# A change to a kernel

A Trainium2 kernel in raw Bass. Each change is traced through the code before it is run; then its result is given, and at the end why.

## The inputs

From the reference program:

~~~python
kernel_name = 'mk_xattn_ffn_d1_seqx_r8_18c863'
~~~

The reference program's inputs, by name, type and shape:

~~~text
x: float32 [8, 128, 512]
ctx_4096: float32 [8, 128, 512]
mask_1x1xSxS2_bk0: bool [1, 1, 128, 128]
L0_xattn_Wq: float32 [512, 4096]
L0_xattn_Wk: float32 [512, 1024]
L0_xattn_Wv: float32 [512, 1024]
L0_xattn_Wo: float32 [4096, 512]
L0_ffn_w1: float32 [1376, 512]
L0_ffn_w2: float32 [1376, 512]
L0_ffn_w3: float32 [512, 1376]
~~~

## The kernel

This version passes the check below. Parts that the changes do not touch are left out, as marked.

~~~python
import numpy as np
import concourse.bass as bass
import concourse.mybir as mybir
B, S, D = 8, 128, 512
TOK = B * S
KT = D // 128
NKV, G, DH = 8, 4, 128
NQ = NKV * G
HID = 1376
# ... lines 10 to 16 stand in the diff
EPS = 1e-5
# ... lines 18 to 21 left out
def nf4_constants():
# ... lines 23 to 25 left out
    for i in range(15):
        d = np.float32(code[i + 1] - code[i])
        for c in (d, np.nextafter(d, np.float32(9)), np.nextafter(d, np.float32(-9))):
            if np.float32(code[i] + c) == code[i + 1]:
                steps.append(float(c))
# ... lines 31 to 37 stand in the diff
    BOUNDS, STEPS = nf4_constants()
    ctx = ExitStack()
    with ctx:
        def sem(name):
            return ctx.enter_context(nc.semaphore(name))
        def sb(name, shape, dt=f32, where=ctx):
            return where.enter_context(nc.sbuf_tensor(name, shape, dt))
        y = sb("y", [128, B, D])
# ... lines 46 to 53 stand in the diff
        bnd = sb("bnd", [128, 15])
        mv = sb("mv", [128, B, 2])
        veps = sb("veps", [128, B])
        half_neg = sb("half_neg", [128, B])
        guess = sb("guess", [128, B])
        corr = sb("corr", [128, B])
        rstd = sb("rstd", [128, B])
# ... lines 61 to 69 stand in the diff
        with ExitStack() as start:
            early = sb("early", [128, 8, 512], f32, start)
        with ExitStack() as down:
            w3h = sb("w3h", [128, HT, D], f32r, down)
        xh = sb("xh", [128, KT, TOK], f32r)
        xl = sb("xl", [128, KT, TOK], f32r)
        with ExitStack() as ffn:
            hh = sb("hh", [128, HT, TOK], f32r, ffn)
            hl = sb("hl", [128, HT, TOK], f32r, ffn)
            with ExitStack() as down:
                w3l = sb("w3l", [128, HT, D], f32r, down)
# ... lines 81 to 85 left out
        vcur = sb("vcur", [128, B, DH + 1])
# ... lines 87 to 92 stand in the diff
        wqh = sb("wqh", [128, G, KT, 128], f32r)
        wql = sb("wql", [128, G, KT, 128], f32r)
# ... lines 95 to 123 left out
        ks_d = nc.dram_tensor("ks_scratch", (NKV, 2, 128, 512), f32, kind="Internal").ap()
# ... lines 125 to 137 stand in the diff
        piece_hi, piece_lo, piece_lo_dve = sem("piece_hi"), sem("piece_lo"), sem("piece_lo_dve")
        k_out = [sem(f"k_out{i}") for i in range(8)]
        v_out = [sem(f"v_out{i}") for i in range(4)]
        k_in = [sem("k_in0"), sem("k_in1")]
        v_in = [sem("v_in0"), sem("v_in1")]
        nf_in, nf_max, nf_norm, nf_above = sem("nf_in"), sem("nf_max"), sem("nf_norm"), sem("nf_above")
        nf_acc, nf_scaled, nf_out = sem("nf_acc"), sem("nf_scaled"), sem("nf_out")
# ... lines 145 to 147 left out
        proj_done, cs_done, roped = sem("proj_done"), sem("cs_done"), sem("roped")
        swapped = [sem("swapped0"), sem("swapped1")]
        vproj_done, v_copied = sem("vproj_done"), sem("v_copied")
        logits_done, tanh_done, exp_done, weights_done = (sem("logits_done"), sem("tanh_done"), sem("exp_done"),
                                                          sem("weights_done"))
# ... lines 153 to 159 stand in the diff
        down_done, final_done, stored = sem("down_done"), sem("final_done"), sem("stored")
        block = ctx.enter_context(nc.Block())
        def wait(eng, what, value):
            if not isinstance(value, int) or value > 0:
                eng.wait_ge(what, value)
        NSTEP = NKV * B
        NUNIT = NKV * 2 * G
# ... lines 167 to 169 left out
        NK = 16
# ... lines 171 to 173 left out
        def nf_bufs(c):
            if c == 0:
                return nfv, nfa
            if c > NKV:
# ... lines 178 to 184 stand in the diff
            if n <= WO0:
                early_pool = len([m for m in range(n) if m in FIRST_POOL])
                wait(eng, piece_lo, early_pool)
# ... lines 188 to 205 left out
        STAGED = 20
        UNITS = [(0, 0), (1, 0), (0, 1), (1, 1)] + [(t, half) for t in range(2, HT) for half in range(2)]
# ... lines 208 to 211 left out
        def first_query(v):
# ... lines 213 to 238 stand in the diff
        def _(sp):
            def piece(n, src, slot):
# ... lines 241 to 253 left out
            def nf_load(c):
                if c == 1:
                    sp.wait_ge(nf_above, 15)
                else:
                    sp.wait_ge(nf_out, nf_stored(c - 2))
# ... lines 259 to 275 stand in the diff
                part = products(ru, slot)
                sp.dma_start(sw[0:64, slot, :], part[64:128, 1, :]).then_inc(swapped[slot], 16)
                sp.dma_start(sw[64:128, slot, :], part[0:64, 1, :]).then_inc(swapped[slot], 16)
# ... lines 279 to 292 left out
            sp.dma_start(mt8[:, :], mask_t).then_inc(mask_in, 16)
            for n in range(5, 16):
                first_piece(n)
# ... lines 296 to 309 stand in the diff
                if v == 8:
                    for i in range(8):
                        wait(sp, k_out[i], 32)
# ... lines 313 to 330 left out
            def head(kv):
                last = kv == NKV - 1
                for b in range(B):
# ... lines 334 to 338 left out
                    if b == 4 and not last:
                        wait(sp, av_done, j)
                        sp.dma_start(vcur[:, 0:4, 0:DH], vs_d[kv + 1, 0]).then_inc(v_in[0], 16)
                    query_swap(j + AHEAD)
# ... lines 343 to 365 stand in the diff
            sp.dma_start(vcur[:, 4:8, 0:DH], vs_d[0, 1]).then_inc(v_in[1], 16)
# ... lines 367 to 401 stand in the diff
                wait(sp, final_done, i + 1)
                sp.dma_start(out_d[b], y[:, b, :]).then_inc(stored, 16)
            wait(sp, stored, 16 * B)
        @block.tensor
        def _(pe):
# ... lines 407 to 413 left out
            def transpose4(out, src, p=128):
                for i in range(4):
                    last = nc.tensor.transpose(out[0:p, i * 128:(i + 1) * 128], src(i), tab[:, 2, :])
                return last
# ... lines 418 to 428 left out
            def out_unit(j):
                kv, b = j // B, j % B
                if b == 0:
# ... lines 432 to 437 stand in the diff
                    ah, al = ath[:, slot, g * 128:(g + 1) * 128], atl[:, slot, g * 128:(g + 1) * 128]
# ... lines 439 to 442 left out
            def first_transposes(i):
                pe.wait_ge(xn_done, i + 1)
                wait(pe, xt_lo, i)
                if i == 0:
# ... lines 447 to 452 stand in the diff
            for u in range(NK):
                half, kv = u // 8, u % 8
                wait(pe, cs_done, u - 1)
# ... lines 456 to 478 left out
                if u == 1:
                    pe.wait_ge(masks, 1)
                    pe.wait_ge(consts, 1)
                    nc.tensor.matmul(trp[:, 0:S], ones[:, :], maskf[:, :], start=True, stop=True)\
# ... lines 483 to 488 stand in the diff
                    pe.wait_ge(roped, NK + 8 * kv + 4 * h + 4)
                    pe.wait_ge(k_in[h], 16 * kv + 16)
                wait(pe, weights_done, j)
                nc.tensor.matmul(lgp[:, :], kcur[:, h, s * 128:(s + 1) * 128],
                                 qT[:, h, :, s * 128:(s + 1) * 128], start=True, stop=True).then_inc(logits_done, 1)
            for v in range(16):
# ... lines 495 to 497 left out
                wait(pe, v_copied, v - 1)
                bs = slice(b * 128, (b + 1) * 128)
                three(prj2[v % 2][:, :], [(cth[:, k, bs], ctl[:, k, bs], wch[c][:, k, :], wcl[c][:, k, :])
# ... lines 501 to 506 stand in the diff
                    if v == 15:
# ... lines 508 to 520 left out
            def head(kv):
                last = kv == NKV - 1
                for b in range(B):
# ... lines 524 to 529 left out
                    if j + 3 < NSTEP:
# ... lines 531 to 560 stand in the diff
                    pe.wait_ge(xt_lo, B + b - 1)
# ... lines 562 to 568 left out
            def hidden(n, w):
                t, half = UNITS[n]
                cs = slice(half * 512, (half + 1) * 512)
                if w == 0:
                    pe.wait_ge(wt_lo, 2 * t + 2)
                    if n in (0, 2):
                        pe.wait_ge(xt_lo, B + 4 * (half + 1))
                    wait(pe, h_done, n - 1)
                return three((prj, prj2)[w][n % 2][:, :],
# ... lines 578 to 584 stand in the diff
            pe.wait_ge(y_done, NSTEP - 1)
            hidden(0, 1).then_inc(gate_done, 1)
            hidden(1, 0)
            token_transposes(6)
# ... lines 589 to 609 stand in the diff
                p = 128 if n < HT - 1 else HLAST
                ah, al = hh[0:p, n, b * 128:(b + 1) * 128], hl[0:p, n, b * 128:(b + 1) * 128]
                nc.tensor.matmul(o, ah, w3h[0:p, n, :], start=n == 0, stop=False)
                nc.tensor.matmul(o, ah, w3l[0:p, n, :], start=False, stop=False)
# ... lines 614 to 620 stand in the diff
                for b in (0, 2, 4, 5, 1, 3, 6):
                    if n == 0 and b == 1:
# ... lines 623 to 635 stand in the diff
            last.then_inc(down_done, 1)
        @block.scalar
        def _(act):
# ... lines 639 to 673 left out
            def first_token_hi(i):
                act.wait_ge(xt_done, i + 1)
                nc.scalar.activation(xh[:, :, i * 128:(i + 1) * 128],
                                     trp[:, :].rearrange("p (k t) -> p k t", k=KT), ACT.Copy).then_inc(xt_hi, 1)
            def key_swap(u):
                act.wait_ge(proj_done, u + 1)
# ... lines 680 to 689 stand in the diff
                    act.dma_start(y[:, :, :], x_d.rearrange("b s d -> s b d")).then_inc(x_in, 16)
                if u == 4:
                    act.dma_start(nfv[:, :], nf_d[:, 0:CH]).then_inc(nf_in, 16)
# ... lines 693 to 697 left out
            for v in range(16):
                act.wait_ge(vproj_done, v + 1)
                wait(act, v_out[v % 4], 16 * (v // 4))
# ... lines 701 to 706 stand in the diff
                    nf_above_bound(0, i)
# ... lines 708 to 722 left out
            def head(kv):
                last = kv == NKV - 1
                for b in range(B):
# ... lines 726 to 734 left out
                    if j + 2 < 8 * NKV - 8:
# ... lines 736 to 741 stand in the diff
                        weight_hi(2)
                    if last and b in (4, 6):
                        token_hi(b - 4)
                        token_hi(b - 3)
# ... lines 746 to 756 stand in the diff
                                     xt_bank(b).rearrange("p (k t) -> p k t", k=KT), ACT.Copy).then_inc(xt_hi, 1)
# ... lines 758 to 761 left out
            def hidden_hi(n):
                t, half = UNITS[n]
                act.wait_ge(h_done, n + 1)
                nc.scalar.activation(hh[:, t, half * 512:(half + 1) * 512], hf[:, n % 2, :], ACT.Copy).then_inc(h_hi, 1)
# ... lines 766 to 776 stand in the diff
            weights(1)
# ... lines 778 to 807 left out
        @block.vector
# ... lines 809 to 829 stand in the diff
                if i == 0:
# ... lines 831 to 919 left out
            for u in range(NK):
# ... lines 921 to 932 left out
                if u in (4, 5, 6):
                    for b in range(2 * u - 8, 2 * u - 6):
# ... lines 935 to 940 stand in the diff
                    normalise(0, nrm)
# ... lines 942 to 944 left out
            def mask(j):
                dve.wait_ge(exp_done, j + 1)
                wait(dve, av_done, j - 1)
                nc.vector.tensor_tensor(eb[:, j % 2, :].rearrange("p (g t) -> p g t", g=G),
# ... lines 949 to 955 stand in the diff
                if 1 <= v < 5:
# ... lines 957 to 968 stand in the diff
                    .then_inc(y_done, 1)
# ... lines 970 to 973 left out
            def head(kv):
                last = kv == NKV - 1
                for b in range(B):
# ... lines 977 to 983 left out
                    nc.vector.tensor_tensor(atl[:, j % 4, :], trp[:, :], as_f32(ath[:, j % 4, :]),
                                            ALU.subtract).then_inc(at_lo, 1)
                    if j + 1 < NSTEP:
                        sums(j + 1)
# ... lines 988 to 995 stand in the diff
                    if u < NUNIT:
                        rope_parts(NK + u, u % 2, csq[:, :, :])
# ... lines 998 to 1020 left out
                    if last and b == 6:
                        dve.wait_ge(y_done, NSTEP - 2)
                        ln_moments(3, range(4, 6))
# ... lines 1024 to 1030 stand in the diff
            rope_parts(NK + AHEAD - 1, (AHEAD - 1) % 2, csq[:, :, :])
            mask(2)
# ... lines 1033 to 1049 left out
            def w3_low(n):
                m = 2 * HT + n
                p = 128 if n < HT - 1 else HLAST
                dve.wait_ge(wt_hi, m + 1)
                if n < 2:
# ... lines 1055 to 1063 stand in the diff
                if n == 1:
# ... lines 1065 to 1071 left out
                    w3_low(n - 2 * HT + 2)
# ... lines 1073 to 1080 stand in the diff
                w3_low(n)
                for c, i in nf_adds(NSTEP + 2 * HT + n - 2):
# ... lines 1083 to 1088 left out
        def _(pool):
# ... lines 1090 to 1107 left out
            def first_low(n):
                pool.wait_ge(piece_hi, n + 1)
                hi, lo = parts(n)
                nc.gpsimd.tensor_tensor(lo, source(n)[0], hi.bitcast(f32), ALU.subtract).then_inc(piece_lo, 1)
            def power(k, tokens):
# ... lines 1113 to 1128 stand in the diff
                    pool.wait_ge(k_out[u - 8], 16)
# ... lines 1130 to 1160 left out
            def head(kv):
# ... lines 1162 to 1168 stand in the diff
                    if j + 2 < 8 * NKV - 8:
# ... lines 1170 to 1175 stand in the diff
                head(kv)
            power(4, range(6, B))
            for n, (t, half) in enumerate(UNITS):
                cs = slice(half * 512, (half + 1) * 512)
# ... lines 1180 to 1186 stand in the diff
            nf_rescale(NKV + 3)
def kernel(x, ctx_4096, mask_1x1xSxS2_bk0, L0_xattn_Wq, L0_xattn_Wk, L0_xattn_Wv, L0_xattn_Wo,
# ... lines 1189 to 1194 left out
    wk = np.asarray(L0_xattn_Wk).reshape(KT, 128, NKV, 128).transpose(2, 1, 0, 3).reshape(8, 128, 512)
    wv = np.asarray(L0_xattn_Wv).reshape(KT, 128, 2, 512).transpose(2, 0, 1, 3).reshape(8, 128, 512)
# ... lines 1197 to 1217 stand in the diff
    build(nc, *args, out)
    r = run_bass_kernel_spmd(nc, [arrays], core_ids=[0])
    return r.results[0]["out"]
~~~

## The check

Each version is built for the chip and then run in the instruction-level simulator with its race detector on. The run must end, and the outputs must be finite and agree with the reference within bounds. A version can fail by a data race, a semaphore race, a deadlock, NaN or inf, wrong values, a read of memory that it has not written, or a refusal by the build. The simulator fills memory that was never written with NaN and refuses most reads of bytes that still belong to an earlier tile.

## Change 1, to the kernel above

~~~diff
--- before.py
+++ after.py
@@ -10,7 +10,6 @@
 HT = -(-HID // 128)
 HLAST = HID - 128 * (HT - 1)
 BLK = 64
-W3_RUNS = [[(0, 5), (21, 27)], [(5, 11), (27, 32)], [(11, 16), (32, 38)], [(16, 21), (38, 43)]]
 NFW = 11 * D
 CH = 22 * BLK
 MULT, CAP = 0.08838834764831845, 30.0
@@ -31,7 +30,7 @@
                 break
     assert len(steps) == 15
     return [float(b) for b in bounds], steps
-def build(nc, x_d, ctx_t, wk_d, wv_d, wq_d, wo_d, nf_d, mask_t, table_d, out_d):
+def build(nc, x_d, ctx_t, wk_d, wv_d, wq_d, wo_d, nf_d, nat_d, mask_t, table_d, out_d):
     from contextlib import ExitStack
     f32, f32r, u8 = mybir.dt.float32, mybir.dt.float32r, mybir.dt.uint8
     ALU, ACT, AX = mybir.AluOpType, mybir.ActivationFunctionType, mybir.AxisListType
@@ -46,8 +45,6 @@
         tab = sb("tab", [128, 3, 128])
         mt8 = sb("mt8", [128, S], u8)
         maskf = sb("maskf", [128, S])
-        nomask = sb("nomask", [128, S])
-        keep = sb("keep", [128, S])
         csq = sb("csq", [128, 2, S])
         ones = sb("ones", [128, 128])
         stat = sb("stat", [128, B, 6])
@@ -61,9 +58,12 @@
         nfv = sb("nfv", [128, CH])
         nfa = sb("nfa", [128, CH])
         nfp = sb("nfp", [128, 2, CH], u8)
-        nfm = sb("nfm", [128, 2, CH // BLK])
+        nat = sb("nat", [128, CH])
+        scl = sb("scl", [128, CH])
         nfg = sb("nfg", [128, CH // BLK])
-        nfr = sb("nfr", [128, CH // BLK])
+        tops = sb("tops", [128, 2, CH // BLK])
+        tops3 = sb("tops3", [128, 2, 4 * CH // BLK])
+        rows = sb("rows", [128, 2, 128])
         stage = sb("stage", [128, 4, 512])
         nrm = sb("nrm", [128, 2, D])
         rs = sb("rs", [128, 4])
@@ -87,6 +87,7 @@
         sb("vcur_end", [128, 120])
         sw = sb("sw", [128, 2, 512])
         eb = sb("eb", [128, 2, 512])
+        nomask, keep = eb[:, 0, 0:S], eb[:, 0, S:2 * S]
         qT = sb("qT", [128, 2, G, 512])
         with ExitStack() as ffn:
             nfw = sb("nfw", [128, CH], f32, ffn)
@@ -125,13 +126,14 @@
         vs_d = nc.dram_tensor("vs_scratch", (NKV, 2, 128, B // 2, DH), f32, kind="Internal").ap()
         dq12 = nc.dram_tensor("dq12_scratch", (128, 2 * NFW), f32, kind="Internal").ap()
         dq3 = nc.dram_tensor("dq3_scratch", (128, NFW), f32, kind="Internal").ap()
+        tops_d = nc.dram_tensor("tops_scratch", (8, 4 * CH // BLK // 2, 128), f32, kind="Internal").ap()
+        tops3_d = nc.dram_tensor("tops3_scratch", (2, 4, 4 * CH // 128, 128), f32, kind="Internal").ap()
         prjs = ctx.enter_context(nc.psum_tensor("prjs", [128, 2, 512], f32))
         bank = [ctx.enter_context(nc.psum_tensor(f"bank{i}", [128, 512], f32)) for i in range(3)]
         avp = ctx.enter_context(nc.psum_tensor("avp", [128, 2, 512], f32))
         trp = ctx.enter_context(nc.psum_tensor("trp", [128, 512], f32))
         prj, prj2, lgp = [prjs[:, 0, :], prjs[:, 1, :]], [bank[0], bank[1]], bank[2]
         key_pair = [prjs, avp]
-        trg = [lgp, trp]
         tab_in, mask_in, x_in = sem("tab_in"), sem("mask_in"), sem("x_in")
         piece_in = [sem(f"piece_in{i}") for i in range(4)]
         early_in = [sem(f"early_in{i}") for i in range(8)]
@@ -153,7 +155,9 @@
         av_done, recip_done, an_done = sem("av_done"), sem("recip_done"), sem("an_done")
         at_done, at_hi, at_lo = sem("at_done"), sem("at_hi"), sem("at_lo")
         out_done, y_done = sem("out_done"), sem("y_done")
-        wt_done, wt_hi, wt_lo = sem("wt_done"), sem("wt_hi"), sem("wt_lo")
+        wt_hi, wt_lo = sem("wt_hi"), sem("wt_lo")
+        nat_in, nf_turned, rows_done, rows_out, scale_in = (sem("nat_in"), sem("nf_turned"), sem("rows_done"),
+                                                            sem("rows_out"), sem("scale_in"))
         gate_done, silu_done, h_done, h_hi, h_lo = (sem("gate_done"), sem("silu_done"), sem("h_done"), sem("h_hi"),
                                                     sem("h_lo"))
         mask_step, key_swapped = sem("mask_step"), sem("key_swapped")
@@ -178,7 +182,16 @@
                 return [(nfw, nfa), (nfv, nfy), (nfa, nfv)][c - NKV - 1]
             return NF_BUF[(2 * c - 4) % 3], NF_BUF[(2 * c - 3) % 3]
         def nf_stored(c):
-            return 32 + 16 * c if c <= NKV else 32 * (c - NKV) + 32 + 16 * NKV
+            return 16 * (c + 1)
+        SCALES = [(1, 0), (0, 0), (1, 1)] + ([x for c in range(2, 9) for x in ((1, c), (0, c - 1))]
+                                            + [(0, 8), (1, 9), (1, 10), (0, 9), (1, 11), (0, 10), (0, 11)])
+        def scale_value(which, c):
+            upto = SCALES[:SCALES.index((which, c)) + 1]
+            return sum(32 if n < 8 else 64 for _, n in upto)
+        ADDS = [(c, i) for c in range(1, 12) for i in range(15)]
+        STREAM = [x for n, add in enumerate(ADDS)
+                  for x in ([(n // 9 + 2, None)] if n % 9 == 0 and n < 90 else []) + [add]]
+        LOOP_ITEMS = STREAM.index((9, 0))
         def products(ru, slot):
             return (cs_start if ru < NK + AHEAD else cs_loop)[:, slot, :, :]
         def split(eng, n):
@@ -213,26 +226,29 @@
             return {7: 0, 9: 1, 11: 2, 12: 3, 13: 4, 14: 5, 15: 6}.get(v)
         def nf_before(slot):
             if slot <= NSTEP:
-                return 122 * min(max(0, slot - 1), 55) // 55
+                return LOOP_ITEMS * min(max(0, slot - 1), 55) // 55
             if slot <= NSTEP + 2 * HT:
-                return 122 + 43 * min(max(slot - NSTEP - 2, 0), 20) // 20
-            return min(165 + max(0, 3 * (slot - NSTEP - 2 * HT) - 1), 16 * 11)
+                return LOOP_ITEMS + 34 * min(max(slot - NSTEP - 2, 0), 20) // 20
+            return min(LOOP_ITEMS + 34 + max(0, 3 * (slot - NSTEP - 2 * HT) - 1), len(STREAM))
+        def nf_items(slot):
+            return STREAM[nf_before(slot):nf_before(slot + 1)] if slot >= 0 else []
         def nf_adds(slot):
-            at = range(nf_before(slot), nf_before(slot + 1))
-            return [(1 + p // 16, p % 16 - p % 16 // 11) for p in at if p % 16 != 10]
-        def nf_prepares(slot):
-            return [c for c in range(2, 12) if nf_before(slot) <= 16 * c - 22 < nf_before(slot + 1)]
+            return [(c, i) for c, i in nf_items(slot) if i is not None]
+        def nf_tops(slot):
+            return [c for c, i in nf_items(slot) if i is None]
+        def nf_norms(slot):
+            return [c + 1 for c, i in nf_items(slot) if i == 9 and c not in (8, 11)]
         def nf_finished(slot):
-            return [c for c in range(1, 12) if nf_before(slot) < 16 * c <= nf_before(slot + 1)]
+            return [c for c, i in nf_items(slot) if i == 14]
         def nf_signs(slot):
             return nf_adds(slot + 1)
         def nf_mask(c, i):
             n = 15 * c + i
             return nfp[:, n % 2, :] if c == 0 else (nfq if c <= NKV else nfz)[:, n % 5, :]
-        def wt_bank(n):
-            return prj[n % 2] if n < 2 else trg[n % 2]
-        def w3_bank(n):
-            return lgp if n == 1 else trp
+        def tops_bank(k, j):
+            return lgp if k < 2 else prj2[(j - 1) % 2]
+        def tops_turned(j):
+            return [min(k, 8) for k in nf_tops(j - 1) if k < 8 or k == 11]
         def xt_bank(b):
             return prj[b % 2][:, :] if b < 4 else avp[:, b % 2, :]
         @block.sync
@@ -259,17 +275,63 @@
                 sp.dma_start(nf_bufs(c)[0][:, :], nf_d[:, c * CH:(c + 1) * CH]).then_inc(nf_in, 16)
             def nf_store(c):
                 sp.wait_ge(nf_scaled, c + 1)
-                acc = nf_bufs(c)[1]
-                if 1 <= c <= NKV:
-                    at = (c - 1) % 2 * NFW + (c - 1) // 2 * CH
-                    sp.dma_start(dq12[:, at:at + CH], acc[:, :]).then_inc(nf_out, 16)
+                to = dq3[:, (c - 8) * CH:(c - 7) * CH] if c >= 8 else dq12[:, c % 2 * NFW + c // 2 * CH:
+                                                                           c % 2 * NFW + c // 2 * CH + CH]
+                sp.dma_start(to, nf_bufs(c)[1][:, :]).then_inc(nf_out, 16)
+            def nat_load(k):
+                wait(sp, nf_max, 3 * k - 2)
+                sp.dma_start(nat[:, :], nat_d[:, k * CH:(k + 1) * CH]).then_inc(nat_in, 16)
+            def rows_store(k):
+                sp.wait_ge(rows_done, k + 1)
+                if k < 8:
+                    sp.dma_start(tops_d[k], rows[0:44, 0, :]).then_inc(rows_out, 16)
                     return
-                at = 0
-                for lo, hi in W3_RUNS[max(0, c - NKV)]:
-                    sp.dma_start(dq3[:, 0:4 * HID].rearrange("p (a e) -> p a e", a=2)[:, :, lo * BLK:hi * BLK],
-                                 acc[:, :].rearrange("p (a e) -> p a e", a=2)[:, :, at * BLK:(at + hi - lo) * BLK])\
-                        .then_inc(nf_out, 16)
-                    at += hi - lo
+                for which in range(2):
+                    for part in range(4):
+                        to = tops3_d[which, part].rearrange("(n q a) r -> q a n r", q=2, a=2)
+                        for q, first in enumerate((part // 2, 21 + (part + 1) // 2)):
+                            for a in range(2):
+                                at = 44 * a + first
+                                sp.dma_start(to[q, a], rows[at:at + 21:2, which, :]).then_inc(rows_out, 16)
+            def scale_load(which, c):
+                if which == 0:
+                    if c in (8, 11):
+                        sp.wait_ge(nf_scaled, c)
+                    else:
+                        sp.wait_ge(nf_norm, c + 2 if c > 0 else 1)
+                else:
+                    wait(sp, nf_norm, c)
+                    wait(sp, nf_scaled, c if c in (1, 9) else c - 1)
+                if c < 8:
+                    sp.wait_ge(rows_out, 16 * (c + 1))
+                    for half in range(2):
+                        at = 22 * which + 11 * half
+                        sp.dma_start(scl[64 * half:64 * half + 64, :],
+                                     tops_d[c, at:at + 11, :].rearrange("r h -> (r h)").partition_broadcast(64))\
+                            .then_inc(scale_in, 16)
+                    return
+                sp.wait_ge(rows_out, 16 * 8 + 16 * 32)
+                for part in range(4):
+                    units = tops3_d[which, part, 11 * (c - 8):11 * (c - 7), :]
+                    sp.dma_start(scl[32 * part:32 * part + 32, :],
+                                 units.rearrange("u r -> (u r)").partition_broadcast(32)).then_inc(scale_in, 16)
+            def nf_transfers(slot):
+                for c in nf_norms(slot - 2):
+                    scale_load(0, c - 1)
+                for c in nf_finished(slot - 1):
+                    nf_store(c)
+                for c in nf_finished(slot - 2):
+                    if c < 7:
+                        nf_load(c + 2)
+                        scale_load(1, c + 2)
+                    if c == 7:
+                        scale_load(0, 8)
+                for k in nf_tops(slot - 2):
+                    if k < 8 or k == 11:
+                        rows_store(min(k, 8))
+                for k in nf_tops(slot - 1):
+                    if k < 11:
+                        nat_load(k + 1)
             def swap(ru, slot):
                 sp.wait_ge(cs_done, ru + 1)
                 wait(sp, roped, ru - 1)
@@ -296,14 +358,28 @@
             for u in range(NK):
                 if u > 0:
                     k_store(u - 1)
+                if u == 3:
+                    nat_load(0)
+                if u == 11:
+                    rows_store(0)
+                    nat_load(1)
+                if u == 12:
+                    scale_load(1, 0)
                 for n in {4: (16,), 5: (17,), 6: (18,), 7: (19,), 13: (20,), 14: (21,), 15: (22,)}.get(u, ()):
                     first_piece(n)
             k_store(NK - 1)
             for n in range(23, 28):
                 first_piece(n)
             for v in range(16):
+                if v == 7:
+                    scale_load(0, 0)
+                if v == 13:
+                    rows_store(1)
+                    nat_load(2)
                 if v == 14:
                     nf_load(1)
+                if v == 15:
+                    scale_load(1, 1)
                 if v == 5:
                     for n in range(28, 32):
                         piece(n, wo_d[n - WO0], n % 4)
@@ -343,23 +419,22 @@
                     if b in (1, 5) and not last:
                         wait(sp, logits_done, j + 3)
                         sp.dma_start(kcur[:, b // 4, :], ks_d[kv + 1, b // 4]).then_inc(k_in[b // 4], 16)
-                    for c in nf_finished(j - 1):
-                        nf_store(c)
-                    for c in nf_finished(j - 2):
-                        if c < NKV - 1:
-                            nf_load(c + 2)
+                    nf_transfers(j)
                     if j == 1:
                         nf_load(2)
+                    if j == 4:
+                        scale_load(1, 2)
                     if last and b == 1:
                         sp.wait_ge(proj_done, NK + NUNIT)
-                        nf_load(NKV + 1)
-                        sp.wait_ge(nf_out, nf_stored(2))
+                        nf_load(9)
+                        scale_load(1, 9)
+                        sp.wait_ge(nf_out, nf_stored(7))
                         for n in range(4):
                             weights_in(n)
             def weights_in(n):
                 if n < 4:
                     split(sp, 8 * NKV + 24)
-                wait(sp, wt_done, n - 3)
+                wait(sp, wt_lo, n - 3)
                 col = (n % 2) * NFW + (n // 2) * D
                 sp.dma_start(stage[:, n % 4, :], dq12[:, col:col + D]).then_inc(piece_in[n % 4], 16)
             sp.dma_start(kcur[:, 1, :], ks_d[0, 1]).then_inc(k_in[1], 16)
@@ -367,35 +442,35 @@
             nf_store(0)
             for kv in range(NKV):
                 head(kv)
-            w3v = dq3[:, 0:4 * HID].rearrange("p (i h) -> p i h", i=4)
             def w3_in(n):
                 m = 2 * HT + n
-                cols = 128 if n < HT - 1 else HLAST
-                if n in (2, 5, 8):
-                    sp.wait_ge(nf_out, nf_stored(NKV + 1 + n // 3))
-                wait(sp, wt_done, m - 3)
-                sp.dma_start(stage[:, m % 4, :].rearrange("p (i h) -> p i h", i=4)[:, :, 0:cols],
-                             w3v[:, :, n * 128:n * 128 + cols]).then_inc(piece_in[m % 4], 16)
+                sp.wait_ge(nf_out, nf_stored(8 + ((n + 1) * D - 1) // CH))
+                wait(sp, wt_lo, m - 3)
+                sp.dma_start(stage[:, m % 4, :], dq3[:, n * D:(n + 1) * D]).then_inc(piece_in[m % 4], 16)
             for n in range(4, 6):
                 weights_in(n)
             for n in range(2 * HT):
                 if n % 2 == 0 and n + 6 < 2 * HT:
                     last_column = (n // 2 + 4) * D - 1
-                    sp.wait_ge(nf_out, nf_stored(2 * (last_column // CH) + 2))
+                    sp.wait_ge(nf_out, nf_stored(2 * (last_column // CH) + 1))
                     weights_in(n + 6)
                     weights_in(n + 7)
+                if n == 0:
+                    sp.wait_ge(nf_out, nf_stored(8))
+                    nf_load(10)
+                    scale_load(1, 10)
+                for c in nf_norms(NSTEP + n - 1):
+                    scale_load(0, c - 1)
                 for c in nf_finished(NSTEP + n - 1):
-                    if c < NKV + 2:
-                        nf_store(c)
+                    nf_store(c)
+                    if c < 11:
+                        scale_load(*((1, c + 2) if c < 10 else (0, 11)))
                 for c in nf_finished(NSTEP + n - 2):
-                    if c < NKV + 2:
+                    if c < 10:
                         nf_load(c + 2)
-            for n in range(4):
+            for n in range(8):
                 w3_in(n)
-            nf_store(NKV + 2)
-            for n in range(4, 8):
-                w3_in(n)
-            nf_store(NKV + 3)
+            nf_store(11)
             for n in range(8, HT):
                 w3_in(n)
             for i, b in enumerate((0, 2, 4, 5, 1, 3, 6, 7)):
@@ -432,6 +507,8 @@
                     split(pe, 8 * kv + 32)
                 pe.wait_ge(at_lo, j + 1)
                 wait(pe, y_done, j - 1)
+                for k in tops_turned(j - 1):
+                    pe.wait_ge(rows_done, k + 1)
                 o, slot = prj2[j % 2][:, :], j % 4
                 wh, wl = woh[kv % 2], wol[kv % 2]
                 for g in range(G):
@@ -447,6 +524,17 @@
                     pe.wait_ge(masks, 2)
                     pe.wait_ge(tab_in, 16)
                 transpose4(trp, lambda k: nrm[:, i % 2, k * 128:(k + 1) * 128]).then_inc(xt_done, 1)
+            def turn_tops(k, j=0):
+                pe.wait_ge(nf_max, 3 * k + 3 if k < 8 else 36)
+                wait(pe, rows_done, k)
+                wait(pe, y_done, j)
+                out = tops_bank(k, j)
+                if k < 8:
+                    last = nc.tensor.transpose(out[0:44, 0:128], tops[:, :, :].rearrange("p w b -> p (w b)"), tab[:, 2, :])
+                else:
+                    for w in range(2):
+                        last = nc.tensor.transpose(out[0:88, w * 128:w * 128 + 128], tops3[:, w, :], tab[:, 2, :])
+                last.then_inc(nf_turned, 1)
             pe.wait_ge(consts, 2)
             for i in range(2):
                 nc.tensor.matmul(lgp[:, 0:448], ones[:, :], vcur[:, 0:4, 0:112], start=True, stop=True)
@@ -483,6 +571,8 @@
                         .then_inc(mask_count, 1)
                 if u >= 11:
                     first_transposes(u - 11)
+                if u == 9:
+                    turn_tops(0)
             def logits(j):
                 kv, h, s = j // B, j % B // 4, j % 4
                 if s == 0:
@@ -501,6 +591,8 @@
                                           for k in range(KT)]).then_inc(vproj_done, 1)
                 if v < 3:
                     first_transposes(5 + v)
+                if v == 11:
+                    turn_tops(1)
                 u = first_query(v)
                 if u is not None:
                     pe.wait_ge(xt_lo, 8)
@@ -531,30 +623,17 @@
                         logits(j + 3)
                     if j + AHEAD < NUNIT:
                         q_unit(j + AHEAD)
-                    if last and b in (2, 3):
-                        weight_transposes(b - 2)
-                    if last and b == 5:
-                        weight_transposes(2)
+                    for k in tops_turned(j):
+                        turn_tops(k, j)
                     if last and b in (4, 6):
                         token_transposes(b - 4)
                         token_transposes(b - 3)
                     if j + 1 < NSTEP:
                         out_unit(j)
-            def weight_transposes(n):
-                pe.wait_ge(piece_in[n % 4], 16 * (STAGED + n // 4 + 1))
-                if n < 2:
-                    pe.wait_ge(cs_done, NK + NUNIT)
-                elif n == 2:
-                    pe.wait_ge(weights_done, NKV * B)
-                elif n == 3:
-                    pe.wait_ge(at_lo, NKV * B)
-                else:
-                    pe.wait_ge(wt_lo, n - 1)
-                transpose4(wt_bank(n), lambda k: stage[:, n % 4, k * 128:(k + 1) * 128]).then_inc(wt_done, 1)
             def token_transposes(b):
                 pe.wait_ge(xn_done, B + b + 1)
                 if b < 2:
-                    pe.wait_ge(wt_lo, b + 1)
+                    pe.wait_ge(cs_done, NK + NUNIT)
                 elif b == 4:
                     pe.wait_ge(an_done, NKV * B)
                 if b in (2, 3, 6, 7):
@@ -578,7 +657,6 @@
                              [(wgh[:, t % 2, w, k, :], wgl[:, t % 2, w, k, :], xh[:, k, cs], xl[:, k, cs])
                               for k in range(KT)])
             hidden(0, 0)
-            weight_transposes(3)
             out_unit(NSTEP - 1)
             token_transposes(4)
             token_transposes(5)
@@ -589,21 +667,7 @@
             token_transposes(7)
             pe.wait_ge(y_done, NSTEP)
             hidden(1, 1).then_inc(gate_done, 1)
-            weight_transposes(4)
-            weight_transposes(5)
-            def w3_transposes(n):
-                m = 2 * HT + n
-                p = 128 if n < HT - 1 else HLAST
-                pe.wait_ge(piece_in[m % 4], 16 * (STAGED + m // 4 + 1))
-                wait(pe, wt_lo, m if n > 2 else m - 1)
-                transpose4(w3_bank(n), lambda i: stage[:, m % 4, i * 128:i * 128 + p], p).then_inc(wt_done, 1)
             for n in range(2, len(UNITS)):
-                t, half = UNITS[n]
-                if n > 3 and half == 0 and t < HT - 1:
-                    weight_transposes(2 * t + 2)
-                    weight_transposes(2 * t + 3)
-                if n == 2 * HT - 1:
-                    w3_transposes(0)
                 hidden(n, 0)
                 hidden(n, 1).then_inc(gate_done, 1)
             def down(b, n, o):
@@ -614,7 +678,6 @@
                 return nc.tensor.matmul(o, al, w3h[0:p, n, :], start=False, stop=n == HT - 1)
             outs = [prj[0][:, :], prj[1][:, :], prj2[0][:, :], prj2[1][:, :], avp[:, 0, :], avp[:, 1, :],
                     lgp[:, :]]
-            w3_transposes(1)
             for n in range(HT):
                 pe.wait_ge(wt_lo, 2 * HT + n + 1)
                 pe.wait_ge(h_lo, units_of(n))
@@ -623,13 +686,9 @@
                         pe.wait_ge(silu_done, 2 * HT)
                     if n == 0 and b == 3:
                         pe.wait_ge(h_done, 2 * HT)
-                    if n == 0 and b == 6:
-                        pe.wait_ge(wt_lo, 2 * HT + 2)
                     last = down(b, n, outs[b])
                     if n == HT - 1:
                         last.then_inc(down_done, 1)
-                if n < HT - 2:
-                    w3_transposes(n + 2)
             pe.wait_ge(final_done, 1)
             for n in range(HT):
                 last = down(B - 1, n, outs[0])
@@ -680,10 +739,21 @@
                 pair = key_pair[u % 2]
                 nc.scalar.activation(pair[0:64, 1, :], pair[64:128, 0, :], ACT.Copy)
                 nc.scalar.activation(pair[64:128, 1, :], pair[0:64, 0, :], ACT.Copy).then_inc(key_swapped, 1)
+            def tops_rows(k, j=0):
+                act.wait_ge(nf_turned, k + 1)
+                wait(act, rows_out, 16 * k)
+                src = tops_bank(k, j)
+                if k < 8:
+                    op = nc.scalar.activation(rows[0:44, 0, :], src[0:44, 0:128], ACT.Copy)
+                else:
+                    op = nc.scalar.activation(rows[0:88, :, :].rearrange("p w d -> p (w d)"), src[0:88, 0:256], ACT.Copy)
+                op.then_inc(rows_done, 1)
             for n in range(7):
                 first_hi(n)
             for u in range(NK):
                 key_swap(u)
+                if u == 10:
+                    tops_rows(0)
                 for n in {0: (7, 8), 1: (9, 10), 2: (11, 12), 3: (13, 14), 4: (15,)}.get(u, ()):
                     first_hi(n)
                 if u == 0:
@@ -701,6 +771,8 @@
                 nc.scalar.activation(vst[:, v % 4, :], prj2[v % 2][:, :], ACT.Copy).then_inc(v_copied, 1)
                 if v < 3:
                     first_token_hi(5 + v)
+                if v == 12:
+                    tops_rows(1)
                 for n in {0: (22, 23), 1: (24,), 2: (25, 26), 3: (27,)}.get(v, ()):
                     first_hi(n)
                 for i in nf_values(v + 1):
@@ -736,6 +808,8 @@
                         high(34 + j)
                     if j + 1 < NSTEP:
                         values(j + 1)
+                    for k in tops_turned(j):
+                        tops_rows(k, j)
                     if last and b in (2, 3):
                         weight_hi(b - 2)
                     if last and b == 5:
@@ -746,11 +820,13 @@
                     for c, i in signs[1:]:
                         nf_above_bound(c, i)
             def weight_hi(n):
-                act.wait_ge(wt_done, n + 1)
+                if n == 0:
+                    act.wait_ge(roped, NK + NUNIT)
+                act.wait_ge(piece_in[n % 4], 16 * (STAGED + n // 4 + 1))
                 if n >= 4:
                     act.wait_ge(gate_done, units_of(n // 2 - 2))
                 nc.scalar.activation(wgh[:, n // 2 % 2, n % 2, :, :],
-                                     wt_bank(n)[:, :].rearrange("p (k h) -> p k h", k=KT), ACT.Copy).then_inc(wt_hi, 1)
+                                     stage[:, n % 4, :].rearrange("p (k h) -> p k h", k=KT), ACT.Copy).then_inc(wt_hi, 1)
             def token_hi(b):
                 act.wait_ge(xt_done, B + b + 1)
                 nc.scalar.activation(xh[:, :, b * 128:(b + 1) * 128],
@@ -766,11 +842,11 @@
             def down_hi(n):
                 m = 2 * HT + n
                 p = 128 if n < HT - 1 else HLAST
-                act.wait_ge(wt_done, m + 1)
+                act.wait_ge(piece_in[m % 4], 16 * (STAGED + m // 4 + 1))
                 if n < 2:
                     act.wait_ge(gate_done, 2 * HT - 1 + n)
-                nc.scalar.activation(w3h[0:p, n, :].rearrange("h (a r q) -> h a q r", a=2, q=2),
-                                     w3_bank(n)[0:p, :].rearrange("h (a q r) -> h a q r", a=2, q=2), ACT.Copy)\
+                nc.scalar.activation(w3h[0:p, n, :].rearrange("h (a r q) -> h q a r", a=2, q=2),
+                                     stage[0:p, m % 4, :].rearrange("h (q a r) -> h q a r", a=2, q=2), ACT.Copy)\
                     .then_inc(wt_hi, 1)
             weights(0)
             high(33)
@@ -809,21 +885,22 @@
         def _(dve):
             def as_f32(ap):
                 return ap.bitcast(f32)
-            def blocks(ap):
-                return ap.rearrange("p (b e) -> p b e", e=BLK)
-            def spread(ap):
-                return ap.rearrange("p (b o) -> p b o", o=1).to_broadcast([128, CH // BLK, BLK])
-            def nf_prepare(c):
-                dve.wait_ge(nf_in, 16 * c + 16)
-                wait(dve, nf_scaled, c - 1)
-                wait(dve, nf_norm, c)
-                top = nfm[:, c % 2, :]
-                nc.vector.tensor_reduce(top, blocks(nf_bufs(c)[0][:, :]), axis=AX.X, op=ALU.max,
-                                        apply_absolute_value=True).then_inc(nf_max, 1)
-                dve.wait_ge(nf_max, 3 * c + 1)
+            def nf_top(k):
+                dve.wait_ge(nat_in, 16 * k + 16)
+                if k < 8:
+                    wait(dve, nf_turned, k)
+                    top, inverse = tops[:, 0, :], tops[:, 1, :]
+                    out = top.rearrange("p (half j) -> p j half", half=2)
+                    src = nat[:, :].rearrange("p (j half e) -> p j half e", half=2, e=BLK)
+                else:
+                    at = slice(22 * (k - 8), 22 * (k - 7))
+                    top, inverse = tops3[:, 0, at], tops3[:, 1, at]
+                    out, src = top, nat[:, :].rearrange("p (b e) -> p b e", e=BLK)
+                nc.vector.tensor_reduce(out, src, axis=AX.X, op=ALU.max, apply_absolute_value=True).then_inc(nf_max, 1)
+                dve.wait_ge(nf_max, 3 * k + 1)
                 nc.vector.scalar_tensor_tensor(nfg[:, :], top, 0.0, top, ALU.is_equal, ALU.add).then_inc(nf_max, 1)
-                dve.wait_ge(nf_max, 3 * c + 2)
-                nc.vector.reciprocal(nfr[:, :], nfg[:, :]).then_inc(nf_max, 1)
+                dve.wait_ge(nf_max, 3 * k + 2)
+                nc.vector.reciprocal(inverse, nfg[:, :]).then_inc(nf_max, 1)
             def nf_add(c, i):
                 n, acc = 15 * c + i, nf_bufs(c)[1]
                 dve.wait_ge(nf_above, n + 1)
@@ -935,6 +1012,8 @@
                         nc.vector.bn_stats(stat[:, b, :], y[:, b, :])
                 if u == 7:
                     ln_moments(0, range(B), 6)
+                if u == 8:
+                    nf_top(0)
                 if u == 9:
                     ln_rstd(0, range(B))
                 if u == 10:
@@ -949,7 +1028,6 @@
                                         lgp[:, :].rearrange("p (g t) -> p g t", g=G),
                                         maskf[:, :].rearrange("p (o t) -> p o t", o=1).to_broadcast([128, G, S]),
                                         ALU.mult).then_inc(weights_done, 1)
-            nf_prepare(0)
             for v in range(16):
                 if v < 3:
                     token(5 + v)
@@ -957,12 +1035,13 @@
                     first_low(19 + 2 * v)
                 for i in nf_values(v):
                     nf_add(0, i)
+                if v == 10:
+                    nf_top(1)
                 if v == 15:
                     mask(0)
                 u = first_query(v)
                 if u is not None:
                     rope_parts(NK + u, u % 2, csq[:, :, :])
-            nf_prepare(1)
             def add_out(unit):
                 dve.wait_ge(out_done, unit + 1)
                 nc.vector.tensor_tensor(y[:, unit % 8, :], prj2[unit % 2][:, :], y[:, unit % 8, :], ALU.add)\
@@ -988,8 +1067,8 @@
                     between = max(1, len(adds) - 1)
                     for c, i in adds[1 - last:between]:
                         nf_add(c, i)
-                    for c in nf_prepares(j):
-                        nf_prepare(c)
+                    for k in nf_tops(j):
+                        nf_top(k)
                     if j + 3 < NSTEP:
                         mask(j + 3)
                     u = j + AHEAD
@@ -1024,7 +1103,7 @@
             def weight_lo(n):
                 dve.wait_ge(wt_hi, n + 1)
                 nc.vector.tensor_tensor(wgl[:, n // 2 % 2, n % 2, :, :],
-                                        wt_bank(n)[:, :].rearrange("p (k h) -> p k h", k=KT),
+                                        stage[:, n % 4, :].rearrange("p (k h) -> p k h", k=KT),
                                         as_f32(wgh[:, n // 2 % 2, n % 2, :, :]), ALU.subtract).then_inc(wt_lo, 1)
             mask(1)
             sums(0)
@@ -1055,9 +1134,9 @@
                     dve.wait_ge(h_done, 2 * HT - 1 + n)
                 if n == 2:
                     dve.wait_ge(h_lo, 2 * HT)
-                nc.vector.tensor_tensor(w3l[0:p, n, :].rearrange("h (a r q) -> h a q r", a=2, q=2),
-                                        w3_bank(n)[0:p, :].rearrange("h (a q r) -> h a q r", a=2, q=2),
-                                        as_f32(w3h[0:p, n, :]).rearrange("h (a r q) -> h a q r", a=2, q=2),
+                nc.vector.tensor_tensor(w3l[0:p, n, :].rearrange("h (a r q) -> h q a r", a=2, q=2),
+                                        stage[0:p, m % 4, :].rearrange("h (q a r) -> h q a r", a=2, q=2),
+                                        as_f32(w3h[0:p, n, :]).rearrange("h (a r q) -> h q a r", a=2, q=2),
                                         ALU.subtract).then_inc(wt_lo, 1)
             for n in range(len(UNITS)):
                 t, half = UNITS[n]
@@ -1073,8 +1152,6 @@
                 if n == 2:
                     weight_lo(4)
                     weight_lo(5)
-                for c in nf_prepares(NSTEP + n):
-                    nf_prepare(c)
                 for c, i in nf_adds(NSTEP + n):
                     nf_add(c, i)
             for n in range(2, HT):
@@ -1113,16 +1190,16 @@
                 pool.wait_ge(ln_var, k + 1)
                 bs = slice(tokens[0], tokens[-1] + 1)
                 nc.gpsimd.tensor_tensor(guess[:, bs], veps[:, bs], half_neg[:, bs], ALU.pow).then_inc(ln_guess, 1)
-            def nf_blocks(buf, by):
-                blocks = buf[:, :].rearrange("p (b e) -> p b e", e=BLK)
-                return nc.gpsimd.tensor_tensor(blocks, blocks, by.rearrange("p (b o) -> p b o", o=1)
-                                               .to_broadcast([128, CH // BLK, BLK]), ALU.mult)
+            def nf_scale(buf):
+                return nc.gpsimd.tensor_tensor(buf[:, :], buf[:, :], scl[:, :], ALU.mult)
             def nf_normalise(c):
-                pool.wait_ge(nf_max, 3 * c + 3)
-                nf_blocks(nf_bufs(c)[0], nfr[:, :]).then_inc(nf_norm, 1)
+                pool.wait_ge(nf_in, 16 * c + 16)
+                pool.wait_ge(scale_in, scale_value(1, c))
+                nf_scale(nf_bufs(c)[0]).then_inc(nf_norm, 1)
             def nf_rescale(c):
                 pool.wait_ge(nf_acc, 15 * c + 15)
-                nf_blocks(nf_bufs(c)[1], nfm[:, c % 2, :]).then_inc(nf_scaled, 1)
+                pool.wait_ge(scale_in, scale_value(0, c))
+                nf_scale(nf_bufs(c)[1]).then_inc(nf_scaled, 1)
             first_low(6)
             for u in range(NK):
                 if u >= 8:
@@ -1162,7 +1239,7 @@
                 last = kv == NKV - 1
                 for b in range(B):
                     j = 8 * kv + b
-                    for c in nf_prepares(j - 1):
+                    for c in nf_norms(j - 1):
                         nf_normalise(c)
                     for c in nf_finished(j - 1):
                         nf_rescale(c)
@@ -1170,6 +1247,8 @@
                         weight_low(34 + j)
                     if j + AHEAD < NUNIT:
                         query_rope(j + AHEAD)
+                    if last and b == 3:
+                        nf_normalise(9)
                     if last and b in (2, 4, 6):
                         power(b // 2, range(b - 2, b))
             for kv in range(NKV):
@@ -1180,7 +1259,7 @@
                 pool.wait_ge(h_hi, n + 1)
                 nc.gpsimd.tensor_tensor(hl[:, t, cs], hf[:, n % 2, :], hh[:, t, cs].bitcast(f32), ALU.subtract)\
                     .then_inc(h_lo, 1)
-                for c in nf_prepares(NSTEP + n):
+                for c in nf_norms(NSTEP + n):
                     nf_normalise(c)
                 for c in nf_finished(NSTEP + n):
                     nf_rescale(c)
@@ -1197,21 +1276,22 @@
     wq = np.asarray(L0_xattn_Wq).reshape(KT, 128, NQ, 128).transpose(2, 1, 0, 3).reshape(NQ, 128, 512)
     wo = np.asarray(L0_xattn_Wo).reshape(NQ, 128, D)
     w1, w2, w3 = (np.asarray(w) for w in (L0_ffn_w1, L0_ffn_w2, L0_ffn_w3))
-    parts = [np.pad(w, ((0, HT * 128 - HID), (0, 0))).reshape(HT, 128, D).transpose(1, 0, 2).reshape(128, NFW)
-             for w in (w1, w2)]
+    w12 = [np.pad(w, ((0, HT * 128 - HID), (0, 0))).reshape(HT, 128, KT, 128) for w in (w1, w2)]
+    by_unit = [w.transpose(3, 0, 2, 1).reshape(128, NFW) for w in w12]
+    by_hid = [w.transpose(1, 0, 2, 3).reshape(128, NFW) for w in w12]
+    third = np.pad(w3, ((0, 0), (0, HT * 128 - HID))).reshape(2, 128, 2, HT, 128).transpose(4, 3, 2, 0, 1)
     by_row = np.pad(w3.reshape(2, 128, 43, BLK).transpose(1, 0, 2, 3), ((0, 0), (0, 0), (0, 1), (0, 0)))
-    cols = [[b for lo, hi in runs for b in range(lo, hi)] for runs in W3_RUNS]
-    third = [by_row[:, :, (c + [43])[:11]].reshape(128, CH) for c in cols]
-    quarters = [w[:, q * CH:(q + 1) * CH] for q in range(4) for w in parts]
-    nf = np.concatenate([third[0]] + quarters + third[1:], axis=1)
+    def in_turn(ws, last):
+        return np.concatenate([w[:, q * CH:(q + 1) * CH] for q in range(4) for w in ws] + [last.reshape(128, NFW)], axis=1)
+    nf, nat = in_turn(by_unit, third), in_turn(by_hid, by_row)
     mask = f(np.asarray(mask_1x1xSxS2_bk0)[0, 0].T)
     inv = (np.float32(1.0) / np.float32(10000.0) ** (np.arange(0, DH, 2, dtype=np.float32) / np.float32(DH))).astype(np.float32)
     phase = np.tile(np.arange(S, dtype=np.float32)[None, :] * inv[:, None], (2, 1)).astype(np.float32)
     sign = np.where(np.arange(DH) < DH // 2, 1.0, -1.0)[:, None]
     table = np.stack([np.cos(phase), sign * np.sin(phase), np.eye(128)], axis=1).astype(np.float32)
-    nc = bacc.Bacc("TRN2", target_bir_lowering=False, num_devices=1)
+    nc = bacc.Bacc("TRN2", target_bir_lowering=False, num_devices=1, dynamic_dma_scratch_size=4096)
     arrays = {"x_in": f(x), "ctx_pieces": f(ct), "wk_pieces": f(wk), "wv_pieces": f(wv), "wq_pieces": f(wq),
-              "wo_pieces": f(wo), "nf_chunks": f(nf), "mask_t": mask, "tables": table}
+              "wo_pieces": f(wo), "nf_chunks": f(nf), "nf_natural": f(nat), "mask_t": mask, "tables": table}
     args = [nc.dram_tensor(name, a.shape, mybir.dt.from_np(a.dtype), kind="ExternalInput").ap()
             for name, a in arrays.items()]
     out = nc.dram_tensor("out", (B, S, D), mybir.dt.float32, kind="ExternalOutput").ap()
~~~

### Trace

1. Hunks in order.
 - `W3_RUNS` goes and `nat_d` arrives. `nomask`/`keep` become views of `eb[:, 0]`.
 - `nfm`, `nfr` go. `nat`, `scl`, `tops`, `tops3`, `rows` arrive, with DRAM `tops_d`, `tops3_d`.
 - `wt_done` goes. `nat_in`, `nf_turned`, `rows_done`, `rows_out`, `scale_in` arrive.
 - `nf_stored(c)` becomes `16 * (c + 1)`. The work list becomes `STREAM`, paced by `nf_before`.
 - SP: `nf_store`, `nat_load`, `rows_store`, `scale_load`, `nf_transfers`; the tail loops are re-ordered.
 - PE: `turn_tops` into `lgp`/`prj2`; weight transposes removed.
 - ACT: `tops_rows`; `weight_hi`/`down_hi` read `stage`. DVE: `nf_top`. Pool: `nf_scale` by `scl`.
 - Host: new `nf`/`nat` layouts and `dynamic_dma_scratch_size=4096`.

2. Space. Added per partition: 5632 + 5632 + 176 + 704 + 1024 = 13168 bytes. Removed: 1024 + 176 + 88 = 1288. Growth is 11880. The Trainium skill's SBUF page puts the descriptor scratch at 16 KiB; if 4096 replaces that, 12288 bytes come back, which exceeds the growth. The full total cannot be formed here.

3. Are the scales right for w1/w2? `by_unit` has partition d%128 and free (n, k, hid). A chunk of 1408 is 11 (n, k) units. `by_hid` has 22 blocks per chunk, split `(j half e)` with j=11. `tops` is filled `(half j)`, so after the transpose row 22*which + 11*half + j holds 128 hid values. `scale_load` takes rows `at:at + 11` into partitions 64*half. The indices agree.

4. Are the w3 scales right? A pair of rows is 2752 elements, 43 blocks. Element (q, hid = 128n + 32*part + e) lies in block 2n + part//2 for q=0, and 21 + 2n + (part+1)//2 for q=1. `first in (part // 2, 21 + (part + 1) // 2)` with step 2 matches. The largest row is 44 + 23 + 20 = 87, inside `rows[0:88]`. Block 43 is the pad, whose zero top is turned to 1 by `ALU.is_equal`, so its reciprocal is finite.

5. Operands. `tops` as [128, 44] transposes to `out[0:44, 0:128]`. For `tops3`, two [128, 88] transposes fill 256 columns. ACT reads PSUM, and Pool touches only SBUF (`scl`, `nf_bufs`). All are legal for their engines.

6. PSUM bank of `turn_tops(k, j)`: `prj2[(j - 1) % 2]`, after `wait(pe, y_done, j)`, so unit j-1 has been added out. The next user, `out_unit(j + 1)`, loops over `tops_turned(j)` and waits `rows_done`. For k=1 at v=11, `lgp` is read by ACT at v=12; PE's `wait(pe, v_copied, v - 1)` at v=15 asks 14, an increment ACT issues after `tops_rows(1)`. That covers logits issued after that wait; their exact place is left out.

7. `rows_out`: store k is gated by `rows_done >= k + 1`, and `tops_rows(k)` waits `rows_out >= 16 * k`, so no two stores are in flight with a partial wait between them. The last set is 2*4*2*2 = 32 DMAs, and the wait is `16 * 8 + 16 * 32`, the full total.

8. `scale_in` and the single `scl`. The issue order in the loop is (1,2) at j=4, then (0,c-1) from `nf_norms` and (1,c+2) from `nf_finished`, then (0,8), then (1,9) at j=57. This equals `SCALES`. Each load first waits for the Pool use of the previous one, by `nf_norm` or `nf_scaled`, so `scl` is not overwritten early.

9. Pacing. NSTEP = 64. `STREAM.index((9, 0))` = 120 adds + 10 tops = 130. `nf_before(55)` = 130*54//55 = 127 and `nf_before(56)` = 130, so (8,12), (8,13), (8,14) fall in slot 55. Add (7,14) is item 114; `nf_before(49)` = 113 and `nf_before(50)` = 115, so chunk 7 ends in slot 49.

10. Does `nf_out` still have one unconfirmed store at each wait? `nf_transfers(50)` issues `nf_store(7)`. At j=51 comes `scale_load(0, 8)`, which waits `nf_scaled` and, for c=8, `rows_out`, not `nf_out`. `nf_transfers(56)` issues `nf_store(8)`, gated only by `nf_scaled >= 9`. At j=57 `nf_load(9)` executes `sp.wait_ge(nf_out, nf_stored(7))`, which is 128.

11. The last earlier `nf_out` wait is `nf_load(8)` with `nf_stored(6)` = 112. So SP has passed no wait on `nf_out` that covers store 7 when it issues store 8, and both add 16 to the same semaphore. Could another line prove store 7 landed before store 8 was issued? Rescale 8 on Pool waits `nf_acc` and `scale_in`. Chunk 8's accumulator is `NF_BUF[1]`, chunk 7's value buffer, so it needs no store; its value buffer `NF_BUF[0]` was gated by store 6. The printed lines show no wait on `nf_out` between the two stores.

12. Does the queue order them? The Trainium skill's DMA page says completion is not FIFO per issuing engine, and that two in-flight DMAs sharing one semaphore let a wait for the earlier pass on the later's increments. Before the change, the loop ended at item 122 while chunk 8 needed item 128, so store 8 came after this wait. The new pacing moved store 8 ahead of it.

13. Are the other `nf_out` waits sound? At n=0 `nf_stored(8)` = 144 is the full total then. `nf_load(11)` waits 160 before store 10. `w3_in(5)` waits 176 before `nf_store(11)`, and `w3_in(8)` asks the full 192. These hold.

14. `nf_in` for loads 9 and 10: `weights_in(7)` asks `wt_lo >= 4`, which should come after Pool's `power(2)`, itself behind `nf_normalise(9)`. The DVE lines linking them are left out.

15. Deadlock: at SP v=15 `scale_load(1, 1)` waits `nf_scaled >= 1`. The place of `nf_rescale(0)` in Pool's code is left out, so this stays undecided.

16. Removed waits: `weights_in` now waits `wt_lo`, incremented by the DVE instruction that reads `stage` last; ACT's read precedes it through `wt_hi`. The reuse of `stage` is closed.

17. Weighing: layout, scales and banks hold where printed. The main doubt is the wait for 128 on `nf_out` at j=57, with no wait on `nf_out` between stores 7 and 8; the order of the code puts both stores before it on every schedule. Forecast: a semaphore race is reported there, unless the detector treats increments from one DMA queue as ordered.

Verdict before the run: it fails with a semaphore race (chance of passing: 36 in 100).

### Result

The version passed the check. It also gave the right result on a Trainium2 chip.

## Why change 1 passed

A near version failed with a data race:

~~~text
PsumBankConflict: PSUM bank conflict (core 0): DVE READ(avp) and the earlier PE WRITE(avp) both use PSUM bank 5, partitions 0-31, and nothing orders them: the earlier instruction is PE instruction #612 and engine DVE is only synchronized with PE instructions through #598.
Prior Instruction I-1759 :  PE Matmult wait:S[rows_done]>=2 out=[dt.float32@avp_set+384:[[1024, 44], [1, 128]]] in=[dt.float32@tab_set+256:[[384, 128], [1, 128]], dt.float32@tops_set:[[44, 128], [1, 44]]] start_tensor_calc=True stop_tensor_calc=True is_transpose=True tile_size=(128, 64) tile_position=(0, 0)  update:S[nf_turned]++1
[cut]
~~~

From that version to this one (the hunks that bear on the fault; 7 others are left out):

~~~diff
--- before.py
+++ after.py
@@ -245,4 +246,8 @@
             n = 15 * c + i
             return nfp[:, n % 2, :] if c == 0 else (nfq if c <= NKV else nfz)[:, n % 5, :]
+        def tops_bank(k, j):
+            return lgp if k < 2 else prj2[(j - 1) % 2]
+        def tops_turned(j):
+            return [min(k, 8) for k in nf_tops(j - 1) if k < 8 or k == 11]
         def xt_bank(b):
             return prj[b % 2][:, :] if b < 4 else avp[:, b % 2, :]
@@ -496,4 +508,6 @@
                 pe.wait_ge(at_lo, j + 1)
                 wait(pe, y_done, j - 1)
+                for k in tops_turned(j - 1):
+                    pe.wait_ge(rows_done, k + 1)
                 o, slot = prj2[j % 2][:, :], j % 4
                 wh, wl = woh[kv % 2], wol[kv % 2]
@@ -511,13 +525,14 @@
                     pe.wait_ge(tab_in, 16)
                 transpose4(trp, lambda k: nrm[:, i % 2, k * 128:(k + 1) * 128]).then_inc(xt_done, 1)
-            def turn_tops(k):
+            def turn_tops(k, j=0):
                 pe.wait_ge(nf_max, 3 * k + 3 if k < 8 else 36)
                 wait(pe, rows_done, k)
+                wait(pe, y_done, j)
+                out = tops_bank(k, j)
                 if k < 8:
-                    out = lgp[0:44, 0:128] if k < 2 else avp[0:44, 0, 384:512]
-                    last = nc.tensor.transpose(out, tops[:, :, :].rearrange("p w b -> p (w b)"), tab[:, 2, :])
+                    last = nc.tensor.transpose(out[0:44, 0:128], tops[:, :, :].rearrange("p w b -> p (w b)"), tab[:, 2, :])
                 else:
                     for w in range(2):
-                        last = nc.tensor.transpose(avp[0:88, w, 384:512], tops3[:, w, :], tab[:, 2, :])
+                        last = nc.tensor.transpose(out[0:88, w * 128:w * 128 + 128], tops3[:, w, :], tab[:, 2, :])
                 last.then_inc(nf_turned, 1)
             pe.wait_ge(consts, 2)
@@ -609,7 +624,6 @@
                     if j + AHEAD < NUNIT:
                         q_unit(j + AHEAD)
-                    for k in nf_tops(j - 1):
-                        if k < 8 or k == 11:
-                            turn_tops(min(k, 8))
+                    for k in tops_turned(j):
+                        turn_tops(k, j)
                     if last and b in (4, 6):
                         token_transposes(b - 4)
@@ -726,12 +740,12 @@
                 nc.scalar.activation(pair[0:64, 1, :], pair[64:128, 0, :], ACT.Copy)
                 nc.scalar.activation(pair[64:128, 1, :], pair[0:64, 0, :], ACT.Copy).then_inc(key_swapped, 1)
-            def tops_rows(k):
+            def tops_rows(k, j=0):
                 act.wait_ge(nf_turned, k + 1)
                 wait(act, rows_out, 16 * k)
+                src = tops_bank(k, j)
                 if k < 8:
-                    src = lgp[0:44, 0:128] if k < 2 else avp[0:44, 0, 384:512]
-                    op = nc.scalar.activation(rows[0:44, 0, :], src, ACT.Copy)
+                    op = nc.scalar.activation(rows[0:44, 0, :], src[0:44, 0:128], ACT.Copy)
                 else:
-                    op = nc.scalar.activation(rows[0:88, :, :], avp[0:88, :, 384:512], ACT.Copy)
+                    op = nc.scalar.activation(rows[0:88, :, :].rearrange("p w d -> p (w d)"), src[0:88, 0:256], ACT.Copy)
                 op.then_inc(rows_done, 1)
             for n in range(7):
@@ -795,7 +809,6 @@
                     if j + 1 < NSTEP:
                         values(j + 1)
-                    for k in nf_tops(j - 1):
-                        if k < 8 or k == 11:
-                            tops_rows(min(k, 8))
+                    for k in tops_turned(j):
+                        tops_rows(k, j)
                     if last and b in (2, 3):
                         weight_hi(b - 2)
~~~

The place most easily broken is the PSUM bank that carries the tops. The near version wrote `avp[0:44, 0, 384:512]`. The message shows that PE write at `avp_set+384`, waiting `S[rows_done]>=2`, which is `wait(pe, rows_done, k)` with k=2. By the allocation order `avp` slot 0 is bank 5. DVE also reads `avp`, and was synchronized with PE only through #598, while the write is #612. Free columns do not help: the PSUM page counts collisions per bank and quadrant.

This version uses `prj2[(j - 1) % 2]`. `wait(pe, y_done, j)` proves that DVE has added unit j-1, the bank's last user. The next writer is `out_unit(j + 1)`, which loops over `tops_turned(j)` and runs `pe.wait_ge(rows_done, k + 1)`, so ACT's copy is finished. DVE's next read there waits `out_done`, behind that. Writer, reader and next writer are thus ordered.

The `nf_out` wait at j=57 was not reported. Printed lines bear on it: `scale_load(0, 8)` at j=51 is issued on SP's queue behind store 7, Pool's `nf_rescale(8)` waits for it on `scale_in`, and `nf_store(8)` waits for that rescale on `nf_scaled`; whether this covers store 7 turns on the detector's treatment of one queue.

The trace in hindsight. Step 17 went wrong as a forecast; the counts and the order of issue that steps 10 to 12 read from the code stand. The counts recheck: store 7 is issued at j=50, store 8 at j=56, and `nf_stored(7)` is 128. Step 11 found no printed wait on `nf_out` between them, and step 17 turned that and the DMA page's hazard into a forecast of a report. The report did not follow: `nf_add` breaks off after `if i == 0:`, so a left-out wait was not excluded, and step 17 itself left the detector's rule for one queue open.

The consequence was not followed either. `weights_in(0)` to `weights_in(3)` read columns below 1024 of each half, all from chunks 0 and 1, long stored; `nf_load(9)` fills `nfw`. So no printed read there needs store 7's bytes. The passing version still has that wait; an early pass on the chip is not run, beyond one right result.

Step 6 closed the real risk correctly, but never ranked it as the riskiest access.

To carry over. When a transpose result is moved into a shared PSUM bank, check by bank that the last reader has signalled before the write and that the next writer waits for the copy out. When a completion wait may cover two DMAs on one semaphore, also trace through the other semaphores whether the first had landed before the second was issued, before calling it the failure.
